# Masked graph attention with ELU, residual and layer normalisation

A Trainium2 kernel in raw Bass, and a series of changes to it. Each change is traced through the code, then its result is given.

The kernel splits the 32 row tiles into groups given by `SIZES`; for each group the GpSimd queue loads adjacency halves into a ring of `RING` mask slots, and VectorE clamps them and searches each row for its largest neighbour score, from which `make_diag` builds a per-row shift. For each of 32 entity blocks TensorE's `turn` puts the turned, shifted mask in one of three PSUM slots `X`, ScalarE's `relus` (in the last group VectorE's `leaky_last`) fills a `leaky` slot, VectorE's `exponents` adds both into a `wts` slot, ScalarE's `weights` applies Exp in place, and TensorE's `weigh` accumulates the result in `acc`. While group g runs, VectorE searches the masks of group g + 1 on the schedule of `searched`, and GpSimd's `finish` calls, placed between and after the loads, complete group g - 1; VectorE's `finish_last` completes the last group. Explicit semaphores order the engines: `x_done`, `leaky_done`, `z_done`, `w_done` and `w_used` count blocks, while `adj_in`, `mask_done`, `top_done` and `diag_done` order the masks.

## The reference

~~~python
import numpy as np
import jax
import jax.numpy as jnp
def _softmax(x, axis=-1):
    return jax.nn.softmax(x, axis=axis)
def _gelu(x):
    return jax.nn.gelu(x, approximate=True)
def _silu(x):
    return jax.nn.silu(x)
def _sigmoid(x):
    return jax.nn.sigmoid(x)
def _layernorm(x, axis=-1, eps=1e-05):
    m = jnp.mean(x, axis=axis, keepdims=True)
    v = jnp.var(x, axis=axis, keepdims=True)
    return (x - m) / jnp.sqrt(v + eps)
def _scatter_add(tgt, idx, src, axis=0):
    return tgt.at[idx].add(src)
def _segment_sum(src, seg, n):
    return jax.ops.segment_sum(src, seg, n)
kernel_name = 'mk_adj_resnorm_d1_adj_r2_fb9445'
def setup_inputs(seed: int=0):
    np.random.seed(seed)
    _w = jnp.asarray
    def _rec_inputs():
        import jax
        import jax.numpy as jnp
        _gk = jax.random.key(seed)
        x = -9.806e-05 + 1 * jax.random.normal(jax.random.fold_in(_gk, 1), (4096, 64), jnp.float32)
        _w = (1.0 + jnp.arange(4096, dtype=jnp.float32)) ** (-0.5)
        _w = _w / _w.mean()
        _pij = jnp.clip(0.000488281 * _w[:, None] * _w[None, :], 0.0, 1.0)
        _a = jax.random.uniform(jax.random.fold_in(_gk, 2), (4096, 4096)) < _pij
        adj = _a.astype(jnp.int32)
        return (x, adj)
    x, adj = _rec_inputs()
    def _L0_gnn_setup():
        import jax, jax.numpy as jnp
        import numpy as np
        ALPHA = 0.2
        NEG_BIG = -9000000000000000.0
        key = jax.random.key(seed)
        k1, k2, k3, k4, k5 = jax.random.split(key, 5)
        N, M, F_in, F_out = (4096, 4096, 64, 64)
        item_embs = jax.random.normal(k1, (N, F_in), dtype=jnp.float32)
        entity_embs = jax.random.normal(k2, (M, F_in), dtype=jnp.float32)
        adj = jax.random.randint(k3, (N, M), 0, 2, dtype=jnp.int32)
        W = jax.random.normal(k4, (F_in, F_out), dtype=jnp.float32)
        a = jax.random.normal(k5, (2 * F_out, 1), dtype=jnp.float32)
        return {'item_embs': item_embs, 'entity_embs': entity_embs, 'adj': adj, 'W': W, 'a': a}
    _L0_gnn_all = _L0_gnn_setup()
    _L0_gnn_in = {k: v for k, v in _L0_gnn_all.items() if k in ('entity_embs', 'W', 'a')}
    del _L0_gnn_all
    return {'x': x, 'adj': adj, 'L0_gnn_entity_embs': _L0_gnn_in['entity_embs'], 'L0_gnn_W': _L0_gnn_in['W'], 'L0_gnn_a': _L0_gnn_in['a']}
def reference(x, adj, L0_gnn_entity_embs, L0_gnn_W, L0_gnn_a):
    import jax
    import jax.numpy as jnp
    def _L0_gnn_ref(item_embs, entity_embs, adj, W, a):
        import jax, jax.numpy as jnp
        import numpy as np
        ALPHA = 0.2
        NEG_BIG = -9000000000000000.0
        F_out = W.shape[1]
        Wh = item_embs @ W
        We = entity_embs @ W
        a1 = a[:F_out, 0]
        a2 = a[F_out:, 0]
        scores = (Wh @ a1)[:, None] + (We @ a2)[None, :]
        e = jnp.where(scores > 0, scores, ALPHA * scores)
        e = jnp.where(adj > 0, e, NEG_BIG)
        attention = jax.nn.softmax(e, axis=1)
        entity_emb_weighted = attention @ entity_embs
        h_prime = entity_emb_weighted + item_embs
        return jax.nn.elu(h_prime)
    x = _layernorm(x + _L0_gnn_ref(x, L0_gnn_entity_embs, adj, L0_gnn_W, L0_gnn_a), axis=-1)
    return x
_drawn_inputs = setup_inputs
def setup_inputs(seed=0):
    import zlib
    import numpy as np
    out = dict(_drawn_inputs(seed))
    spreads = {}
    factors = {}
    for name, (base, spread) in spreads.items():
        noise = np.random.default_rng([zlib.crc32(name.encode()), seed]).standard_normal(out[name].shape)
        drawn = base * np.exp(spread * noise) if base else spread * noise
        out[name] = jnp.asarray(drawn.astype(out[name].dtype))
    for name, factor in factors.items():
        out[name] = (out[name] * factor).astype(out[name].dtype)
    return out
~~~

## The kernel

This version passes the check below.

~~~python
import numpy as np
import concourse.bass as bass
from concourse import mybir
from contextlib import ExitStack
P = 128
N, M, F = 4096, 4096, 64
SIZES = (5, 8, 8, 7, 4)
T = max(SIZES)
NG = len(SIZES)
TILE0 = [sum(SIZES[:g]) for g in range(NG)]
NT = N // P
NB = M // P
H = M // 2
HB = NB // 2
HALVES = [(g, f, t) for g in range(NG) for f in range(2) for t in range(SIZES[g])]
RING = 28
AHEAD = 4
SLOTS = 4
PARTS = 6
SUM_BLOCKS = 7
LAG = 4
FA = F + 1
ALPHA = 0.2
BIG = 8192.0
EPS = 1e-5
def attention_layernorm(nc, x, adj, ent_blocks, turned_in, weights_in, out):
    fp32, bf16, i32 = mybir.dt.float32, mybir.dt.bfloat16, mybir.dt.int32
    ALU, ACT, AX = mybir.AluOpType, mybir.ActivationFunctionType, mybir.AxisListType
    def rows(a, g):
        part = a[P * TILE0[g]:P * (TILE0[g] + SIZES[g]), :]
        return part.rearrange("(p t) m -> p t m", p=P)
    ctx = ExitStack()
    with ctx:
        def sb(name, shape, dt):
            return ctx.enter_context(nc.sbuf_tensor(name, shape, dt))
        def sem(name):
            return ctx.enter_context(nc.semaphore(name))
        mask = sb("mask", [P, RING, H], bf16)
        qn = sb("qn", [P, M], bf16)
        found = sb("found", [P, H], bf16)
        pb = sb("pb", [P, N], fp32)
        ent_sb = sb("ent_sb", [P, NB, FA], fp32)
        x_sb = sb("x_sb", [P, T, F], fp32)
        leaky = sb("leaky", [P, SLOTS, P * T], fp32)
        wts = sb("wts", [P, SLOTS, P * T], fp32)
        diag = sb("diag", [P, 2, T, P], bf16)
        ident = sb("ident", [P, P], bf16)
        w_sb = sb("w_sb", [F, 2 * F + 2], fp32)
        a_rep = sb("a_rep", [F, 2, P], fp32)
        wa_rep = sb("wa_rep", [P, 2, P], fp32)
        wa2_row = sb("wa2_row", [P, F], fp32)
        onesf = sb("onesf", [P, P], fp32)
        identf = sb("identf", [P, P], fp32)
        acc_sb = sb("acc_sb", [FA, P * T], fp32)
        qcol = sb("qcol", [P, NB], fp32)
        q_hi = sb("q_hi", [P, NB], fp32)
        q_lo = sb("q_lo", [P, NB], fp32)
        pcol = sb("pcol", [P, NT], fp32)
        qm = sb("qm", [P, 2], fp32)
        qg = sb("qg", [P, 2], fp32)
        margin = sb("margin", [P, 1], fp32)
        qabs = sb("qabs", [P, 1], fp32)
        qrange = sb("qrange", [P, 1], fp32)
        qmin_neg = sb("qmin_neg", [P, 1], fp32)
        qmin = sb("qmin", [P, 1], fp32)
        qinv = sb("qinv", [P, 1], fp32)
        qoff = sb("qoff", [P, 1], fp32)
        top = sb("top", [P, 2, NT], fp32)
        empty = sb("empty", [P, NT], fp32)
        st = sb("st", [P, 4, T], fp32)
        ent_sum = sb("ent_sum", [P, FA], fp32)
        h = sb("h", [P, T, FA], fp32)
        e = sb("e", [P, T, F], fp32)
        y = sb("y", [P, T, F], fp32)
        total = sb("total", [P, T], fp32)
        minus1 = sb("minus1", [P, T], fp32)
        mean = sb("mean", [P, T], fp32)
        var = sb("var", [P, T], fp32)
        rstd = sb("rstd", [P, T], fp32)
        mhalf = sb("mhalf", [P, T], fp32)
        y_out = sb("y_out", [P, T, F], fp32)
        ent_wa2 = wts[:, 0:2, :].rearrange("p s (b f) -> p (s b) f", f=F)
        turned = mask[:, RING - 4:RING, :].rearrange("p t m -> p (t m)").bitcast(fp32)
        X = [ctx.enter_context(nc.psum_tensor(f"X{i}", [P, P * T], fp32)) for i in range(3)]
        acc = [ctx.enter_context(nc.psum_tensor(f"acc{i}", [P, 512], fp32)) for i in range(2)]
        bank = [X[i][:, 512 * k:512 * k + 512] for i in range(3) for k in range(2)] + [a[:, :] for a in acc]
        w_in = sem("w_in")
        cols_in = [sem(f"cols_in{k}") for k in range(2)]
        ent_in = sem("ent_in")
        adj_in = [sem(f"adj_in{i}") for i in range(AHEAD)]
        x_in = sem("x_in")
        out_done = sem("out_done")
        ident_done = sem("ident_done")
        const_done = sem("const_done")
        wa_zero = sem("wa_zero")
        wa_mm = sem("wa_mm")
        wa_done = sem("wa_done")
        rep_done = sem("rep_done")
        qcol_step = sem("qcol_step")
        qmax_done = sem("qmax_done")
        q_all = sem("q_all")
        q_step = sem("q_step")
        q_parts = sem("q_parts")
        scale_done = sem("scale_done")
        q_mm = sem("q_mm")
        p_mm = sem("p_mm")
        q_lo_rows = sem("q_lo_rows")
        q_hi_rows = sem("q_hi_rows")
        p_rows = sem("p_rows")
        pcol_mm = sem("pcol_mm")
        pcol_done = sem("pcol_done")
        sum_mm = sem("sum_mm")
        sum_done = sem("sum_done")
        top_done = sem("top_done")
        mask_done = sem("mask_done")
        st_step = sem("st_step")
        diag_done = sem("diag_done")
        x_done = sem("x_done")
        leaky_done = sem("leaky_done")
        leaky_last_done = sem("leaky_last_done")
        z_done = sem("z_done")
        w_done = sem("w_done")
        w_used = sem("w_used")
        acc_free = sem("acc_free")
        sums_done = sem("sums_done")
        sums_free = sem("sums_free")
        ep_step = sem("ep_step")
        att_done = sem("att_done")
        elu_step = sem("elu_step")
        elu_done = sem("elu_done")
        y_done = sem("y_done")
        last_step = sem("last_step")
        last_att_done = sem("last_att_done")
        last_elu_done = sem("last_elu_done")
        last_var_done = sem("last_var_done")
        last_rstd_done = sem("last_rstd_done")
        last_done = sem("last_done")
        block = ctx.enter_context(nc.Block())
        SUMS = LAG + 3
        passes = []
        for g in range(NG):
            passes += [(g, b) for b in range(SUMS)] + [(g - 1, None)] * (g > 0) + [(g, b) for b in range(SUMS, NB)]
        passes.append((NG - 1, None))
        place = {at: n for n, at in enumerate(passes)}
        def slot(g, b):
            return X[place[g, b] % len(X)]
        def searched(g, b):
            return 0 if g + 1 == NG else -(-(b + 1) * 2 * SIZES[g + 1] // NB)
        qneg = top[:, 0, 0:NB]
        def sums_at(t):
            return slice(512 * (t // 4) + FA * (t % 4), 512 * (t // 4) + FA * (t % 4) + FA)
        def cols(g):
            return P * SIZES[g]
        def acc_parts(g):
            return [(a, min(512, cols(g) - 512 * a)) for a in range(-(-cols(g) // 512))]
        def blocks_before(n):
            g, f, _ = HALVES[n]
            return NB * g + HB * (f + 1)
        def halves_before(g):
            return 2 * TILE0[g]
        @block.sync
        def _(sp):
            sp.dma_start(w_sb[:, :], weights_in).then_inc(w_in, 16)
            sp.dma_start(ent_sb[:, :, 0:F], ent_blocks).then_inc(ent_in, 16)
            for k in range(2):
                sp.dma_start(turned[:, H * k:H * k + H], turned_in[:, H * k:H * k + H]).then_inc(cols_in[k], 16)
            sp.dma_start(x_sb[:, 0:SIZES[0], :], rows(x, 0)).then_inc(x_in, 16)
            for g in range(NG):
                if g < NG - 1:
                    sp.wait_ge(y_done, g + 1)
                else:
                    sp.wait_ge(last_done, 1)
                sp.dma_start(rows(out, g), y_out[:, 0:SIZES[g], :]).then_inc(out_done, 16)
                if g + 1 < NG:
                    sp.dma_start(x_sb[:, 0:SIZES[g + 1], :], rows(x, g + 1)).then_inc(x_in, 16)
            sp.wait_ge(out_done, 16 * NG)
        @block.gpsimd
        def _(pool):
            pool.memset(ident[:, :], 0.0).then_inc(ident_done, 1)
            pool.memset(identf[:, :], 0.0).then_inc(ident_done, 1)
            pool.memset(minus1[:, :], -1.0).then_inc(ident_done, 1)
            pool.wait_ge(ident_done, 3)
            pool.affine_select(out=identf[:, :], in_=identf[:, :], compare_op=ALU.not_equal, fill=1.0,
                               base=0, pattern=[[-1, P]], channel_multiplier=1).then_inc(ident_done, 1)
            pool.affine_select(out=ident[:, :], in_=ident[:, :], compare_op=ALU.not_equal, fill=1.0,
                               base=0, pattern=[[-1, P]], channel_multiplier=1).then_inc(ident_done, 1)
            def load(n):
                g, f, t = HALVES[n]
                if n == RING - 4:
                    pool.wait_ge(pcol_mm, 2)
                if n >= RING and (n == RING or blocks_before(n - RING) != blocks_before(n - RING - 1)):
                    pool.wait_ge(x_done, blocks_before(n - RING))
                if n >= AHEAD:
                    pool.wait_ge(mask_done, n - AHEAD + 1)
                pool.dma_start(mask[:, n % RING, :], rows(adj, g)[:, t, H * f:H * f + H]).then_inc(adj_in[n % AHEAD], 16)
            chained = [0]
            def chain(ins):
                chained[0] += 1
                ins.then_inc(ep_step, 1)
                pool.wait_ge(ep_step, chained[0])
            def add_up(total, src, n):
                width = F // 2
                while width:
                    to = e[:, 0:n, 0:width] if width > 1 else total[:, 0:n].unsqueeze(2)
                    chain(pool.tensor_tensor(to, src[:, 0:n, 0:width], src[:, 0:n, width:2 * width], ALU.add))
                    src, width = e, width // 2
            def finish(g, part):
                n = SIZES[g]
                y_g, e_g, x_gr = y[:, 0:n, :], e[:, 0:n, :], x_sb[:, 0:n, :]
                small = lambda a: a[:, 0:n]
                spread = lambda a: a[:, 0:n].unsqueeze(2).to_broadcast([P, n, F])
                if part == 0:
                    h_g, none = h[:, 0:n, 0:F], empty[:, TILE0[g]:TILE0[g] + n]
                    pool.wait_ge(diag_done, g + 1)
                    pool.wait_ge(sum_done, 1)
                    chain(pool.tensor_tensor(e_g, ent_sum[:, 0:F].unsqueeze(1).to_broadcast([P, n, F]),
                                             none.unsqueeze(2).to_broadcast([P, n, F]), ALU.mult))
                    chain(pool.tensor_scalar(small(total), none, float(M), 0.0, ALU.mult, ALU.add))
                    pool.wait_ge(sums_free, g + 1)
                    chain(pool.tensor_tensor(small(total).unsqueeze(2), small(total).unsqueeze(2), h[:, 0:n, F:FA], ALU.add))
                    chain(pool.tensor_tensor(h_g, h_g, e_g, ALU.add))
                    pool.wait_ge(x_in, 16 * (g + 1))
                    chain(pool.tensor_tensor(small(total), small(total), small(minus1), ALU.pow))
                    chain(pool.tensor_tensor(y_g, h_g, spread(total), ALU.mult))
                    pool.tensor_tensor(y_g, y_g, x_gr, ALU.add).then_inc(att_done, 1)
                elif part == 1:
                    pool.wait_ge(elu_done, g + 1)
                    chain(pool.tensor_tensor(y_g, y_g, e_g, ALU.add))
                    chain(pool.tensor_tensor(y_g, y_g, x_gr, ALU.add))
                elif part == 2:
                    add_up(mean, y, n)
                    chain(pool.tensor_scalar(small(mean), small(mean), 1.0 / F, 0.0, ALU.mult, ALU.add))
                elif part == 3:
                    chain(pool.tensor_tensor(y_g, y_g, spread(mean), ALU.subtract))
                    chain(pool.tensor_tensor(e_g, y_g, y_g, ALU.mult))
                elif part == 4:
                    add_up(var, e, n)
                    chain(pool.tensor_scalar(small(var), small(var), 1.0 / F, EPS, ALU.mult, ALU.add))
                    chain(pool.tensor_tensor(small(rstd), small(var), small(mhalf), ALU.pow))
                else:
                    if g >= 1:
                        pool.wait_ge(out_done, 16 * g)
                    pool.tensor_tensor(y_out[:, 0:n, :], y_g, spread(rstd), ALU.mult).then_inc(y_done, 1)
            pool.wait_ge(w_in, 16)
            pool.wait_ge(ent_in, 16)
            for n in range(AHEAD):
                load(n)
            pool.wait_ge(qmax_done, 2)
            pool.partition_all_reduce(qg[:, :], qm[:, :], P, bass.bass_isa.ReduceOp.max).then_inc(q_all, 1)
            parts = []
            for g in range(NG - 1):
                first = halves_before(g + 2) + searched(g + 1, SUMS) - 1 + AHEAD if g + 2 < NG else len(HALVES)
                parts += [(first + (part and part + 1), g, part) for part in range(PARTS)]
            for n in range(AHEAD, len(HALVES)):
                load(n)
                while parts[0][0] == n:
                    finish(*parts.pop(0)[1:])
            for _, g, part in parts:
                finish(g, part)
            n = SIZES[NG - 1]
            pool.wait_ge(last_var_done, 1)
            pool.tensor_tensor(rstd[:, 0:n], var[:, 0:n], mhalf[:, 0:n], ALU.pow).then_inc(last_rstd_done, 1)
        @block.scalar
        def _(act):
            act.wait_ge(const_done, 2)
            act.activation(rstd[:, :], mhalf[:, :], ACT.Exp)
            act.wait_ge(scale_done, 1)
            for c in range(4, 8):
                act.wait_ge(q_mm, c + 1)
                act.activation(qn[:, 512 * c:512 * c + 512], bank[c], ACT.Identity, bias=qoff[:, :],
                               scale=qinv[:, :]).then_inc(q_hi_rows, 1)
            for c in range(8):
                act.wait_ge(p_mm, c + 1)
                act.activation(pb[:, 512 * c:512 * c + 512], bank[c], ACT.Copy,
                               scale=1 - ALPHA).then_inc(p_rows, 1)
            act.wait_ge(p_rows, 8)
            act.wait_ge(q_parts, 1)
            def weights(g, b, c):
                part = wts[:, c, 0:cols(g)]
                act.wait_ge(z_done, NB * g + b + 1)
                act.activation(part, part, ACT.Exp, bias=q_lo[:, bass.ds(b, 1)]).then_inc(w_done, 1)
            def relus(g, b, c):
                act.activation(leaky[:, c, 0:cols(g)], pb[:, P * TILE0[g]:P * TILE0[g] + cols(g)], ACT.Relu,
                               bias=q_hi[:, bass.ds(b, 1)]).then_inc(leaky_done, 1)
            def elu(g):
                y_g, e_g = y[:, 0:SIZES[g], :], e[:, 0:SIZES[g], :]
                act.wait_ge(att_done, g + 1)
                act.activation(e_g, y_g, ACT.Relu, scale=-1.0).then_inc(elu_step, 1)
                act.wait_ge(elu_step, 2 * g + 1)
                act.activation(e_g, e_g, ACT.Exp, scale=-1.0).then_inc(elu_step, 1)
                act.activation(y_g, y_g, ACT.Relu)
                act.wait_ge(elu_step, 2 * g + 2)
                act.activation(e_g, e_g, ACT.Copy, bias=-1.0).then_inc(elu_done, 1)
            def take_acc(g):
                act.wait_ge(w_used, NB * g + NB)
                if g:
                    act.wait_ge(sums_done, g)
                for a, n in acc_parts(g):
                    ins = act.activation(acc_sb[:, 512 * a:512 * a + n], acc[a][0:FA, 0:n], ACT.Copy)
                ins.then_inc(acc_free, 1)
            def take_sums(g):
                act.wait_ge(sums_done, g + 1)
                for k in range(0, SIZES[g], 4):
                    n = min(4, SIZES[g] - k)
                    ins = act.activation(h[:, k:k + n, :].rearrange("p t f -> p (t f)"),
                                         slot(g, None)[:, 128 * k:128 * k + FA * n], ACT.Copy)
                ins.then_inc(sums_free, 1)
            def turns(g, first, last):
                with act.Fori(first, last) as v:
                    for c in range(SLOTS):
                        weights(g, SLOTS * v + c - SLOTS, c)
                        if g < NG - 1:
                            relus(g, SLOTS * v + c, c)
            for g in range(NG):
                by_act = g < NG - 1
                for c in range(SLOTS):
                    if g:
                        weights(g - 1, NB - SLOTS + c, c)
                    if by_act:
                        relus(g, c, c)
                if g:
                    take_acc(g - 1)
                turns(g, 1, 2)
                if g:
                    take_sums(g - 1)
                turns(g, 2, 4)
                if g:
                    elu(g - 1)
                turns(g, 4, NB // SLOTS)
            for c in range(SLOTS):
                weights(NG - 1, NB - SLOTS + c, c)
            take_acc(NG - 1)
            act.wait_ge(last_att_done, 1)
            e_last = e[:, 0:SIZES[NG - 1], :]
            act.activation(e_last, e_last, ACT.Exp).then_inc(last_elu_done, 1)
        @block.vector
        def _(dve):
            def clamp(n):
                part = mask[:, n % RING, :]
                dve.wait_ge(adj_in[n % AHEAD], 16 * (n // AHEAD + 1))
                dve.tensor_scalar(part, part, 1.0, 0.0, ALU.min, ALU.max).then_inc(mask_done, 1)
            dve.memset(onesf[:, :], 1.0).then_inc(const_done, 1)
            dve.memset(mhalf[:, :], -0.5).then_inc(const_done, 1)
            dve.memset(wa_rep[:, :, :], 0.0).then_inc(wa_zero, 1)
            dve.memset(ent_sb[:, :, F:FA], 1.0).then_inc(const_done, 1)
            dve.wait_ge(const_done, 1)
            dve.wait_ge(w_in, 16)
            dve.tensor_tensor(a_rep[:, :, :], onesf[0:F, :].unsqueeze(1).to_broadcast([F, 2, P]),
                              w_sb[:, 2 * F:2 * F + 2].unsqueeze(2).to_broadcast([F, 2, P]), ALU.mult).then_inc(rep_done, 1)
            dve.wait_ge(wa_mm, 1)
            dve.wait_ge(wa_zero, 1)
            dve.tensor_copy(wa_rep[0:F, 0, :], bank[0][0:F, P:2 * P]).then_inc(wa_done, 1)
            dve.tensor_copy(wa_rep[F:2 * F, 1, :], bank[0][F:2 * F, 0:P]).then_inc(wa_done, 1)
            dve.tensor_copy(wa2_row[:, :], bank[0][:, 2 * P:2 * P + F]).then_inc(wa_done, 1)
            dve.wait_ge(wa_done, 3)
            dve.wait_ge(ent_in, 16)
            dve.tensor_tensor(ent_wa2[:, :, :], ent_sb[:, :, 0:F], wa2_row[:, :].unsqueeze(1).to_broadcast([P, NB, F]),
                              ALU.mult).then_inc(qcol_step, 1)
            dve.wait_ge(qcol_step, 1)
            dve.tensor_reduce(qcol[:, :], ent_wa2[:, :, :], AX.X, ALU.add).then_inc(qcol_step, 1)
            dve.wait_ge(qcol_step, 2)
            dve.tensor_reduce(qm[:, 0:1], qcol[:, :], AX.X, ALU.max).then_inc(qmax_done, 1)
            dve.tensor_scalar(qneg, qcol[:, :], -1.0, None, ALU.mult).then_inc(q_step, 1)
            dve.wait_ge(q_step, 1)
            dve.tensor_reduce(qm[:, 1:2], qneg, AX.X, ALU.max).then_inc(qmax_done, 1)
            dve.tensor_scalar(q_hi[:, :], qcol[:, :], 1 - ALPHA, None, ALU.mult)
            dve.tensor_scalar(q_lo[:, :], qcol[:, :], ALPHA, None, ALU.mult).then_inc(q_parts, 1)
            dve.wait_ge(q_all, 1)
            dve.tensor_tensor(qabs[:, :], qg[:, 0:1], qg[:, 1:2], ALU.max)
            dve.tensor_tensor(qrange[:, :], qg[:, 0:1], qg[:, 1:2], ALU.add).then_inc(q_step, 1)
            dve.wait_ge(q_step, 2)
            dve.tensor_scalar(margin[:, :], qrange[:, :], 0.01, 1e-6, ALU.mult, ALU.add).then_inc(q_step, 1)
            dve.wait_ge(q_step, 3)
            dve.scalar_tensor_tensor(margin[:, :], qabs[:, :], 1e-4, margin[:, :], ALU.mult, ALU.add).then_inc(q_step, 1)
            dve.wait_ge(q_step, 4)
            dve.tensor_tensor(qmin_neg[:, :], qg[:, 1:2], margin[:, :], ALU.add)
            dve.scalar_tensor_tensor(qrange[:, :], margin[:, :], 2.0, qrange[:, :], ALU.mult, ALU.add).then_inc(q_step, 1)
            dve.wait_ge(q_step, 5)
            dve.reciprocal(qinv[:, :], qrange[:, :]).then_inc(q_step, 1)
            dve.tensor_scalar(qmin[:, :], qmin_neg[:, :], -1.0, None, ALU.mult)
            dve.wait_ge(q_step, 6)
            dve.tensor_tensor(qoff[:, :], qmin_neg[:, :], qinv[:, :], ALU.mult).then_inc(scale_done, 1)
            clamp(0)
            for i in range(2):
                dve.wait_ge(q_mm, 2 * i + 2)
                dve.tensor_scalar(qn[:, 1024 * i:1024 * i + 1024], X[i][:, :], qmin_neg[:, :], qinv[:, :], ALU.add,
                                  ALU.mult).then_inc(q_lo_rows, 1)
            dve.wait_ge(q_lo_rows, 2)
            def search(n):
                if n + 1 < len(HALVES):
                    clamp(n + 1)
                g, f, t = HALVES[n]
                dve.wait_ge(mask_done, n + 1)
                if n:
                    dve.wait_ge(top_done, n)
                dve.tensor_tensor_reduce(out=found[:, :], in0=mask[:, n % RING, :], in1=qn[:, H * f:H * f + H],
                                         scale=1.0, scalar=0.0, op0=ALU.mult, op1=ALU.max,
                                         accum_out=top[:, f, TILE0[g] + t:TILE0[g] + t + 1]).then_inc(top_done, 1)
            def make_diag(g):
                m = SIZES[g]
                s = slice(TILE0[g], TILE0[g] + m)
                n = 6 * g
                dve.wait_ge(top_done, halves_before(g) + 2 * m)
                dve.tensor_tensor(st[:, 3, 0:m], top[:, 0, s], top[:, 1, s], ALU.max).then_inc(st_step, 1)
                dve.wait_ge(st_step, n + 1)
                dve.tensor_scalar(empty[:, s], st[:, 3, 0:m], 0.0, None, ALU.is_le)
                dve.tensor_scalar(st[:, 0, 0:m], st[:, 3, 0:m], qrange[:, :], qmin[:, :], ALU.mult, ALU.add).then_inc(st_step, 1)
                dve.wait_ge(st_step, n + 2)
                dve.tensor_tensor(st[:, 1, 0:m], st[:, 0, 0:m], pcol[:, s], ALU.add).then_inc(st_step, 1)
                dve.wait_ge(st_step, n + 3)
                dve.tensor_scalar(st[:, 2, 0:m], st[:, 1, 0:m], 0.0, 1 - ALPHA, ALU.max, ALU.mult).then_inc(st_step, 1)
                dve.wait_ge(st_step, n + 4)
                dve.scalar_tensor_tensor(st[:, 2, 0:m], st[:, 0, 0:m], ALPHA, st[:, 2, 0:m], ALU.mult, ALU.add).then_inc(st_step, 1)
                dve.wait_ge(st_step, n + 5)
                dve.tensor_scalar(st[:, 3, 0:m], st[:, 2, 0:m], -1.0, BIG, ALU.mult, ALU.add).then_inc(st_step, 1)
                dve.wait_ge(st_step, n + 6)
                dve.tensor_tensor(diag[:, g % 2, 0:m], ident[:, :].unsqueeze(1).to_broadcast([P, m, P]),
                                  st[:, 3, 0:m].unsqueeze(2).to_broadcast([P, m, P]), ALU.mult).then_inc(diag_done, 1)
            def leaky_last(b):
                g = NG - 1
                dve.wait_ge(z_done, NB * g + b - SLOTS + 1)
                dve.tensor_scalar(leaky[:, b % SLOTS, 0:cols(g)], pb[:, P * TILE0[g]:P * TILE0[g] + cols(g)],
                                  q_hi[:, b:b + 1], 0.0, ALU.add, ALU.max).then_inc(leaky_last_done, 1)
            def exponents(g, b):
                i, n = NB * g + b, cols(g)
                if i >= SLOTS:
                    dve.wait_ge(w_used, i - SLOTS + 1)
                dve.wait_ge(x_done, i + 1)
                if g < NG - 1:
                    dve.wait_ge(leaky_done, i + 1)
                else:
                    dve.wait_ge(leaky_last_done, b + 1)
                dve.scalar_tensor_tensor(wts[:, i % SLOTS, 0:n], slot(g, b)[:, 0:n], -BIG, leaky[:, i % SLOTS, 0:n],
                                         ALU.add, ALU.add).then_inc(z_done, 1)
            def finish_last():
                g, n = NG - 1, SIZES[NG - 1]
                y_g, e_g, x_gr = y[:, 0:n, :], e[:, 0:n, :], x_sb[:, 0:n, :]
                spread = lambda a: a[:, 0:n].unsqueeze(2).to_broadcast([P, n, F])
                chained = [0]
                def chain(ins):
                    chained[0] += 1
                    ins.then_inc(last_step, 1)
                    dve.wait_ge(last_step, chained[0])
                dve.wait_ge(y_done, g)
                dve.wait_ge(sums_done, g + 1)
                for t in range(n):
                    row = TILE0[g] + t
                    ins = dve.scalar_tensor_tensor(h[:, t, :], ent_sum[:, :], empty[:, row:row + 1],
                                                   slot(g, None)[:, sums_at(t)], ALU.mult, ALU.add)
                chain(ins)
                chain(dve.reciprocal(total[:, 0:n], h[:, 0:n, F]))
                dve.wait_ge(x_in, 16 * (g + 1))
                chain(dve.tensor_tensor(y_g, h[:, 0:n, 0:F], spread(total), ALU.mult))
                chain(dve.tensor_tensor(y_g, y_g, x_gr, ALU.add))
                dve.tensor_scalar(e_g, y_g, 0.0, None, ALU.min).then_inc(last_att_done, 1)
                chain(dve.scalar_tensor_tensor(y_g, y_g, 0.0, x_gr, ALU.max, ALU.add))
                dve.wait_ge(last_elu_done, 1)
                chain(dve.scalar_tensor_tensor(y_g, e_g, -1.0, y_g, ALU.add, ALU.add))
                chain(dve.tensor_reduce(mean[:, 0:n], y_g, AX.X, ALU.add))
                chain(dve.scalar_tensor_tensor(y_g, spread(mean), -1.0 / F, y_g, ALU.mult, ALU.add))
                chain(dve.tensor_tensor(e_g, y_g, y_g, ALU.mult))
                chain(dve.tensor_reduce(var[:, 0:n], e_g, AX.X, ALU.add))
                dve.tensor_scalar(var[:, 0:n], var[:, 0:n], 1.0 / F, EPS, ALU.mult, ALU.add).then_inc(last_var_done, 1)
                dve.wait_ge(last_rstd_done, 1)
                dve.wait_ge(out_done, 16 * g)
                dve.tensor_tensor(y_out[:, 0:n, :], y_g, spread(rstd), ALU.mult).then_inc(last_done, 1)
            def supertile(g):
                if g == NG - 1:
                    leaky_last(0)
                for b in range(NB):
                    for n in range(searched(g, b - 1), searched(g, b)):
                        search(halves_before(g + 1) + n)
                        if n == 2 * SIZES[g + 1] - 1:
                            make_diag(g + 1)
                    if g == NG - 1 and b + 1 < NB:
                        leaky_last(b + 1)
                    exponents(g, b)
            for n in range(2 * SIZES[0]):
                if n == SIZES[0]:
                    dve.wait_ge(q_hi_rows, 4)
                search(n)
            dve.wait_ge(pcol_mm, 1)
            dve.tensor_copy(pcol[:, 0:SIZES[0]], acc[0][:, 512 - NT:512 - NT + SIZES[0]]).then_inc(pcol_done, 1)
            dve.wait_ge(pcol_done, 1)
            make_diag(0)
            dve.wait_ge(pcol_mm, 2)
            dve.tensor_copy(pcol[:, SIZES[0]:NT], acc[1][:, 512 - NT + SIZES[0]:512]).then_inc(pcol_done, 1)
            dve.wait_ge(sum_mm, 1)
            dve.tensor_reduce(ent_sum[:, :], acc[1][:, 0:FA * SUM_BLOCKS].rearrange("p (b f) -> p f b", f=FA),
                              AX.X, ALU.add).then_inc(sum_done, 1)
            for g in range(NG):
                supertile(g)
            finish_last()
        @block.tensor
        def _(pe):
            pe.wait_ge(w_in, 16)
            pe.wait_ge(rep_done, 1)
            pe.matmul(bank[0][:, 0:2 * P], w_sb[:, 0:2 * F], a_rep[:, :, :].rearrange("f k m -> f (k m)"), start=True, stop=True)
            pe.matmul(bank[0][:, 2 * P:2 * P + F], a_rep[:, 1, :], w_sb[:, 0:F], start=True, stop=True).then_inc(wa_mm, 1)
            pe.wait_ge(wa_done, 3)
            for c in range(8):
                if c % 4 == 0:
                    pe.wait_ge(cols_in[c // 4], 16)
                pe.matmul(bank[c], wa_rep[:, 0, :], turned[:, 512 * c:512 * c + 512], start=True, stop=True).then_inc(q_mm, 1)
            for c in range(8):
                if c < 4:
                    pe.wait_ge(q_lo_rows, c // 2 + 1)
                else:
                    pe.wait_ge(q_hi_rows, c - 3)
                pe.matmul(bank[c], wa_rep[:, 1, :], turned[:, 512 * c:512 * c + 512], start=True, stop=True).then_inc(p_mm, 1)
            def p_cols(a, first, last):
                for t in range(first, last):
                    ins = pe.matmul(acc[a][:, 512 - NT + t:512 - NT + t + 1], turned[:, P * t:P * t + P], wa_rep[:, 1, 0:1], start=True, stop=True)
                ins.then_inc(pcol_mm, 1)
            pe.wait_ge(p_rows, 7)
            p_cols(0, 0, SIZES[0])
            pe.wait_ge(p_rows, 8)
            pe.wait_ge(ent_in, 16)
            pe.wait_ge(const_done, 3)
            for b in range(0, NB, SUM_BLOCKS):
                k = min(SUM_BLOCKS, NB - b)
                ins = pe.matmul(acc[1][:, 0:FA * k], onesf[:, :], ent_sb[:, b:b + k, :].rearrange("p b f -> p (b f)"),
                                start=(b == 0), stop=(b + k >= NB))
            ins.then_inc(sum_mm, 1)
            p_cols(1, SIZES[0], NT)
            pe.wait_ge(pcol_done, 1)
            pe.wait_ge(ident_done, 5)
            def slot_free(g, b):
                n = place[g, b] - len(X)
                if n >= 0:
                    before, block = passes[n]
                    if block is None:
                        pe.wait_ge(sums_free, before + 1)
                    else:
                        pe.wait_ge(z_done, NB * before + block + 1)
            def turn(g, b):
                first = halves_before(g) + SIZES[g] * (b // HB)
                slot_free(g, b)
                for t in range(SIZES[g]):
                    ins = pe.matmul(slot(g, b)[:, P * t:P * t + P],
                                    mask[:, (first + t) % RING, P * (b % HB):P * (b % HB) + P],
                                    diag[:, g % 2, t, :], start=True, stop=True)
                ins.then_inc(x_done, 1)
            def weigh(g, b):
                i = NB * g + b
                pe.wait_ge(w_done, i + 1)
                if g and b == 0:
                    pe.wait_ge(acc_free, g)
                for a, n in acc_parts(g):
                    ins = pe.matmul(acc[a][0:FA, 0:n], ent_sb[:, b, :], wts[:, i % SLOTS, 512 * a:512 * a + n],
                                    start=(b == 0), stop=(b == NB - 1))
                ins.then_inc(w_used, 1)
            def turn_back(g):
                pe.wait_ge(acc_free, g + 1)
                slot_free(g, None)
                for t in range(SIZES[g]):
                    ins = pe.transpose(slot(g, None)[:, sums_at(t)],
                                       acc_sb[:, P * t:P * t + P], identf[0:FA, 0:FA])
                ins.then_inc(sums_done, 1)
            for g in range(NG):
                pe.wait_ge(diag_done, g + 1)
                for b in range(NB):
                    turn(g, b)
                    if g and b == SUMS - 1:
                        turn_back(g - 1)
                    if b >= LAG:
                        weigh(g, b - LAG)
                    elif g:
                        weigh(g - 1, NB + b - LAG)
            for b in range(NB - LAG, NB):
                weigh(NG - 1, b)
            turn_back(NG - 1)
def kernel(x, adj, L0_gnn_entity_embs, L0_gnn_W, L0_gnn_a):
    import concourse.bacc as bacc
    from concourse.bass_utils import run_bass_kernel_spmd
    x, adj, ent = np.asarray(x), np.asarray(adj), np.asarray(L0_gnn_entity_embs)
    w, a = np.asarray(L0_gnn_W), np.asarray(L0_gnn_a)
    parts = [x[P * a:P * (a + n)].reshape(P, n, F).transpose(2, 1, 0).reshape(F, P * n) for a, n in zip(TILE0, SIZES)]
    xT = np.concatenate(parts, axis=1)
    ent_blocks = ent.reshape(NB, P, F).transpose(1, 0, 2)
    turned_in = np.concatenate([ent.T, xT], axis=0)
    weights_in = np.concatenate([w.T, w.T, a.reshape(2, F).T], axis=1)
    arrays = {"x": x, "adj": adj, "ent_blocks": ent_blocks, "turned_in": turned_in, "weights_in": weights_in}
    arrays = {k: np.ascontiguousarray(v) for k, v in arrays.items()}
    nc = bacc.Bacc("TRN2", target_bir_lowering=False, num_devices=1)
    args = {k: nc.dram_tensor(f"{k}_dram", v.shape, mybir.dt.from_np(v.dtype), kind="ExternalInput").ap()
            for k, v in arrays.items()}
    out = nc.dram_tensor("out_dram", (N, F), mybir.dt.float32, kind="ExternalOutput").ap()
    attention_layernorm(nc, **args, out=out)
    r = run_bass_kernel_spmd(nc, [{f"{k}_dram": v for k, v in arrays.items()}], core_ids=[0])
    return r.results[0]["out_dram"]
~~~

## The check

Each version is built for the chip and then run in the instruction-level simulator with its race detector on. The run must end, and the outputs must be finite and agree with the reference within bounds. A version can fail by a data race (a PSUM bank conflict among them), a semaphore race, a deadlock, NaN or inf, wrong values, a read of memory that it has not written, or a refusal by the build. The simulator fills memory that was never written with NaN and refuses most reads of bytes that still belong to an earlier tile.

## Change 1, to the kernel above

~~~diff
--- before.py
+++ after.py
@@ -4,7 +4,7 @@
 from contextlib import ExitStack
 P = 128
 N, M, F = 4096, 4096, 64
-SIZES = (5, 8, 8, 7, 4)
+SIZES = (4, 8, 8, 7, 5)
 T = max(SIZES)
 NG = len(SIZES)
 TILE0 = [sum(SIZES[:g]) for g in range(NG)]
@@ -13,12 +13,14 @@
 H = M // 2
 HB = NB // 2
 HALVES = [(g, f, t) for g in range(NG) for f in range(2) for t in range(SIZES[g])]
-RING = 28
+RING = 26
 AHEAD = 4
-SLOTS = 4
+SLOTS = 5
 PARTS = 6
 SUM_BLOCKS = 7
-LAG = 4
+ACT_FIRST, ACT_LAST = 5, 3
+AHEAD_LEAKY = 4
+LAG = 5
 FA = F + 1
 ALPHA = 0.2
 BIG = 8192.0
@@ -113,6 +115,7 @@
         sum_done = sem("sum_done")
         top_done = sem("top_done")
         mask_done = sem("mask_done")
+        act_mask_done = sem("act_mask_done")
         st_step = sem("st_step")
         diag_done = sem("diag_done")
         x_done = sem("x_done")
@@ -153,6 +156,13 @@
             return P * SIZES[g]
         def acc_parts(g):
             return [(a, min(512, cols(g) - 512 * a)) for a in range(-(-cols(g) // 512))]
+        def by_act(n):
+            g = HALVES[n][0]
+            return n >= ACT_FIRST if g == 0 else n % 2 == 1 if g == 1 else n % 4 == 3 if g <= ACT_LAST else False
+        def masks_of(act_ones, n):
+            return sum(by_act(m) == act_ones for m in range(n + 1))
+        def mask_made(engine, n):
+            engine.wait_ge(act_mask_done if by_act(n) else mask_done, masks_of(by_act(n), n))
         def blocks_before(n):
             g, f, _ = HALVES[n]
             return NB * g + HB * (f + 1)
@@ -191,7 +201,7 @@
                 if n >= RING and (n == RING or blocks_before(n - RING) != blocks_before(n - RING - 1)):
                     pool.wait_ge(x_done, blocks_before(n - RING))
                 if n >= AHEAD:
-                    pool.wait_ge(mask_done, n - AHEAD + 1)
+                    mask_made(pool, n - AHEAD)
                 pool.dma_start(mask[:, n % RING, :], rows(adj, g)[:, t, H * f:H * f + H]).then_inc(adj_in[n % AHEAD], 16)
             chained = [0]
             def chain(ins):
@@ -275,13 +285,17 @@
                                scale=1 - ALPHA).then_inc(p_rows, 1)
             act.wait_ge(p_rows, 8)
             act.wait_ge(q_parts, 1)
-            def weights(g, b, c):
-                part = wts[:, c, 0:cols(g)]
+            def signs(n):
+                part = mask[:, n % RING, :]
+                act.wait_ge(adj_in[n % AHEAD], 16 * (n // AHEAD + 1))
+                act.activation(part, part, ACT.Sign).then_inc(act_mask_done, 1)
+            def weights(g, b):
+                part = wts[:, (NB * g + b) % SLOTS, 0:cols(g)]
                 act.wait_ge(z_done, NB * g + b + 1)
-                act.activation(part, part, ACT.Exp, bias=q_lo[:, bass.ds(b, 1)]).then_inc(w_done, 1)
-            def relus(g, b, c):
-                act.activation(leaky[:, c, 0:cols(g)], pb[:, P * TILE0[g]:P * TILE0[g] + cols(g)], ACT.Relu,
-                               bias=q_hi[:, bass.ds(b, 1)]).then_inc(leaky_done, 1)
+                act.activation(part, part, ACT.Exp, bias=q_lo[:, b:b + 1]).then_inc(w_done, 1)
+            def relus(g, b):
+                act.activation(leaky[:, (NB * g + b) % SLOTS, 0:cols(g)], pb[:, P * TILE0[g]:P * TILE0[g] + cols(g)], ACT.Relu,
+                               bias=q_hi[:, b:b + 1]).then_inc(leaky_done, 1)
             def elu(g):
                 y_g, e_g = y[:, 0:SIZES[g], :], e[:, 0:SIZES[g], :]
                 act.wait_ge(att_done, g + 1)
@@ -305,30 +319,28 @@
                     ins = act.activation(h[:, k:k + n, :].rearrange("p t f -> p (t f)"),
                                          slot(g, None)[:, 128 * k:128 * k + FA * n], ACT.Copy)
                 ins.then_inc(sums_free, 1)
-            def turns(g, first, last):
-                with act.Fori(first, last) as v:
-                    for c in range(SLOTS):
-                        weights(g, SLOTS * v + c - SLOTS, c)
-                        if g < NG - 1:
-                            relus(g, SLOTS * v + c, c)
+            for n in range(halves_before(1)):
+                if by_act(n):
+                    signs(n)
             for g in range(NG):
-                by_act = g < NG - 1
-                for c in range(SLOTS):
-                    if g:
-                        weights(g - 1, NB - SLOTS + c, c)
-                    if by_act:
-                        relus(g, c, c)
-                if g:
-                    take_acc(g - 1)
-                turns(g, 1, 2)
-                if g:
-                    take_sums(g - 1)
-                turns(g, 2, 4)
-                if g:
-                    elu(g - 1)
-                turns(g, 4, NB // SLOTS)
-            for c in range(SLOTS):
-                weights(NG - 1, NB - SLOTS + c, c)
+                for b in range(NB):
+                    if g and b == AHEAD_LEAKY:
+                        take_acc(g - 1)
+                    if g and b == 8:
+                        take_sums(g - 1)
+                    if g and b == 16:
+                        elu(g - 1)
+                    for n in range(searched(g, b - 1), searched(g, b)):
+                        if by_act(halves_before(g + 1) + n):
+                            signs(halves_before(g + 1) + n)
+                    if b >= AHEAD_LEAKY:
+                        weights(g, b - AHEAD_LEAKY)
+                    elif g:
+                        weights(g - 1, NB + b - AHEAD_LEAKY)
+                    if g < NG - 1:
+                        relus(g, b)
+            for b in range(NB - AHEAD_LEAKY, NB):
+                weights(NG - 1, b)
             take_acc(NG - 1)
             act.wait_ge(last_att_done, 1)
             e_last = e[:, 0:SIZES[NG - 1], :]
@@ -387,10 +399,10 @@
                                   ALU.mult).then_inc(q_lo_rows, 1)
             dve.wait_ge(q_lo_rows, 2)
             def search(n):
-                if n + 1 < len(HALVES):
+                if n + 1 < len(HALVES) and not by_act(n + 1):
                     clamp(n + 1)
                 g, f, t = HALVES[n]
-                dve.wait_ge(mask_done, n + 1)
+                mask_made(dve, n)
                 if n:
                     dve.wait_ge(top_done, n)
                 dve.tensor_tensor_reduce(out=found[:, :], in0=mask[:, n % RING, :], in1=qn[:, H * f:H * f + H],
@@ -419,7 +431,7 @@
             def leaky_last(b):
                 g = NG - 1
                 dve.wait_ge(z_done, NB * g + b - SLOTS + 1)
-                dve.tensor_scalar(leaky[:, b % SLOTS, 0:cols(g)], pb[:, P * TILE0[g]:P * TILE0[g] + cols(g)],
+                dve.tensor_scalar(leaky[:, (NB * g + b) % SLOTS, 0:cols(g)], pb[:, P * TILE0[g]:P * TILE0[g] + cols(g)],
                                   q_hi[:, b:b + 1], 0.0, ALU.add, ALU.max).then_inc(leaky_last_done, 1)
             def exponents(g, b):
                 i, n = NB * g + b, cols(g)
~~~

The change alters SIZES, RING, SLOTS and LAG, unrolls the ScalarE loop with AHEAD_LEAKY, and gives some masks to a Sign activation counted by act_mask_done. Two things are to be checked: whether every reader and reloader of a mask half waits on the semaphore and count of the engine that made it, and whether relus refills a leaky slot only after the exponents call that read it.

`signs(n)` increments `act_mask_done` and `clamp(n)` increments `mask_done`, each in ascending n; ScalarE takes 5, 6, 7, 9, 11 and so on. `mask_made` picks the semaphore by `by_act(n)` and the count by `masks_of`: half 8 needs `mask_done` 6 (halves 0–4 and 8), half 9 needs `act_mask_done` 4. `search(n)` awaits half n and `load(n)` awaits half n - 4. `turn` follows `diag_done`, which follows all searches of its group, and a reload follows `x_done`. `load(34)` awaits 48, that is `turn(1, 15)`, and `clamp(34)` comes only at block 18 of group 1, `signs(35)` at block 22. Every reader follows the right engine, and no load is needed too early.

With i = `NB * g + b`, `relus` fills slot i % 5, last read by exponents i - 5. The `weights` call before it, for i - 4, awaits `z_done` i - 3, which covers exponents through i - 4. `exponents` awaits `w_used` i - 4, whose weigh i - 5 follows turn i, and turn i needs no exponents later than i - 2. Both hold without a circle.

Verdict: it passes the check.

Result: the version passed the check.

## Change 2, on top of change 1

~~~diff
--- before.py
+++ after.py
@@ -13,13 +13,13 @@
 H = M // 2
 HB = NB // 2
 HALVES = [(g, f, t) for g in range(NG) for f in range(2) for t in range(SIZES[g])]
-RING = 26
+RING = 28
 AHEAD = 4
-SLOTS = 5
+SLOTS = 4
 PARTS = 6
 SUM_BLOCKS = 7
 ACT_FIRST, ACT_LAST = 5, 3
-AHEAD_LEAKY = 4
+AHEAD_LEAKY = 5
 LAG = 5
 FA = F + 1
 ALPHA = 0.2
~~~

The change sets RING to 28, SLOTS to 4 and AHEAD_LEAKY to 5, leaving LAG at 5. Two things are to be checked: whether the z_done count awaited before relus(g, b) covers the exponents call that last read the same leaky slot, and whether the w_used count that exponents awaits can be reached with weigh running LAG blocks behind turn.

Let i = `NB * g + b`. `relus` writes leaky slot i % 4, which `exponents` number i - 4 was the last to read. Covering that read takes `z_done` i - 3. The `weights` call before it is for block i - 5 and awaits only i - 4.

In group 0 the gap is wider. For b = 0 to 4 the test `b >= AHEAD_LEAKY` is false and g is 0, so no `weights` call is made. `relus(0, 4)` therefore writes slot 0, filled by `relus(0, 0)`, with no wait on `z_done`. The only ScalarE wait between them is in `signs(9)`, on `adj_in`, and that load does not depend on `exponents`. The second write to slot 0 is ordered neither after the first nor after the read by `exponents(0, 0)`.

`exponents` i awaits `w_used` i - 3, so weigh i - 4. TensorE reaches it after turn i + 1, which needs no exponents later than i - 1, so that wait can be met. The refill of `leaky` is a data race.

Verdict: it fails with a data race.

Result: the version failed with a data race.

~~~text
RaceCondition: Single-core race (core 0)
WRITE(leaky) without proper synchronization with prior op WRITE(leaky) which is Activation instruction #17, but this WRITE is only synchronized with Activation instructions through #14.
Prior Instruction I-489 : ACT Activation out=[dt.float32@leaky_set:[[4096, 128], [1, 512]]] in=[dt.float32@pb_set:[[4096, 128], [1, 512]], dt.float32@q_hi_set:[[32, 128], [1, 1]], 1, 0] func=ActivationFunctionType.Relu  update:S[leaky_done]++1
Current Instruction I-495 : ACT Activation out=[dt.float32@leaky_set:[[4096, 128], [1, 512]]] in=[dt.float32@pb_set:[[4096, 128], [1, 512]], dt.float32@q_hi_set+4:[[32, 128], [1, 1]], 1, 0] func=ActivationFunctionType.Relu  update:S[leaky_done]++1
~~~

## Change 3, on top of change 1

~~~diff
--- before.py
+++ after.py
@@ -13,14 +13,13 @@
 H = M // 2
 HB = NB // 2
 HALVES = [(g, f, t) for g in range(NG) for f in range(2) for t in range(SIZES[g])]
-RING = 26
+RING = 28
 AHEAD = 4
-SLOTS = 5
+SLOTS = 4
 PARTS = 6
 SUM_BLOCKS = 7
 ACT_FIRST, ACT_LAST = 5, 3
-AHEAD_LEAKY = 4
-LAG = 5
+LAG = 4
 FA = F + 1
 ALPHA = 0.2
 BIG = 8192.0
@@ -290,11 +289,11 @@
                 act.wait_ge(adj_in[n % AHEAD], 16 * (n // AHEAD + 1))
                 act.activation(part, part, ACT.Sign).then_inc(act_mask_done, 1)
             def weights(g, b):
-                part = wts[:, (NB * g + b) % SLOTS, 0:cols(g)]
+                part = wts[:, b % SLOTS, 0:cols(g)]
                 act.wait_ge(z_done, NB * g + b + 1)
                 act.activation(part, part, ACT.Exp, bias=q_lo[:, b:b + 1]).then_inc(w_done, 1)
             def relus(g, b):
-                act.activation(leaky[:, (NB * g + b) % SLOTS, 0:cols(g)], pb[:, P * TILE0[g]:P * TILE0[g] + cols(g)], ACT.Relu,
+                act.activation(leaky[:, b % SLOTS, 0:cols(g)], pb[:, P * TILE0[g]:P * TILE0[g] + cols(g)], ACT.Relu,
                                bias=q_hi[:, b:b + 1]).then_inc(leaky_done, 1)
             def elu(g):
                 y_g, e_g = y[:, 0:SIZES[g], :], e[:, 0:SIZES[g], :]
@@ -324,22 +323,22 @@
                     signs(n)
             for g in range(NG):
                 for b in range(NB):
-                    if g and b == AHEAD_LEAKY:
+                    if g and b == SLOTS:
                         take_acc(g - 1)
-                    if g and b == 8:
+                    if g and b == 2 * SLOTS:
                         take_sums(g - 1)
-                    if g and b == 16:
+                    if g and b == 4 * SLOTS:
                         elu(g - 1)
                     for n in range(searched(g, b - 1), searched(g, b)):
                         if by_act(halves_before(g + 1) + n):
                             signs(halves_before(g + 1) + n)
-                    if b >= AHEAD_LEAKY:
-                        weights(g, b - AHEAD_LEAKY)
+                    if b >= SLOTS:
+                        weights(g, b - SLOTS)
                     elif g:
-                        weights(g - 1, NB + b - AHEAD_LEAKY)
+                        weights(g - 1, NB + b - SLOTS)
                     if g < NG - 1:
                         relus(g, b)
-            for b in range(NB - AHEAD_LEAKY, NB):
+            for b in range(NB - SLOTS, NB):
                 weights(NG - 1, b)
             take_acc(NG - 1)
             act.wait_ge(last_att_done, 1)
@@ -431,7 +430,7 @@
             def leaky_last(b):
                 g = NG - 1
                 dve.wait_ge(z_done, NB * g + b - SLOTS + 1)
-                dve.tensor_scalar(leaky[:, (NB * g + b) % SLOTS, 0:cols(g)], pb[:, P * TILE0[g]:P * TILE0[g] + cols(g)],
+                dve.tensor_scalar(leaky[:, b % SLOTS, 0:cols(g)], pb[:, P * TILE0[g]:P * TILE0[g] + cols(g)],
                                   q_hi[:, b:b + 1], 0.0, ALU.add, ALU.max).then_inc(leaky_last_done, 1)
             def exponents(g, b):
                 i, n = NB * g + b, cols(g)
~~~

The change sets RING to 28 and SLOTS and LAG to 4, replaces AHEAD_LEAKY by SLOTS, and indexes wts and leaky by b % SLOTS in weights, relus and leaky_last. Two things are to be checked: whether b % SLOTS names the slot that exponents and weigh take from NB * g + b, and whether the z_done wait in weights protects the leaky slot that relus next overwrites.

`exponents` and `weigh` use (`NB * g + b`) % `SLOTS`. `NB` is 32 and `SLOTS` is 4, and 32g is a multiple of 4 for every g, so this equals b % 4. `weights`, `relus` and `leaky_last` therefore name the same `wts` and `leaky` slots as the other two in all five groups.

With i = `NB * g + b`, the leaky slot that `relus` fills was last read by exponents i - 4. `weights` for block i - 4 stands just before it and awaits `z_done` i - 3, which means exponents 0 to i - 4. For b below 4 in a later group the call is `weights(g - 1, 28 + b)`, again block i - 4; in group 0 the first four slots are new. `leaky_last` awaits `z_done` i - 3 itself.

`exponents` awaits `w_used` i - 3, and weigh i - 4 follows turn i in the same step of TensorE's loop because `LAG` is 4. `take_acc(g - 1)` at b = 4 needs the weigh after `turn(g, 3)`, whose slot `exponents(g, 0)` frees; `relus(g, 0)` is already issued.

Verdict: it passes the check.

Result: the version passed the check.

## Change 4, on top of change 1

~~~diff
--- before.py
+++ after.py
@@ -18,8 +18,8 @@
 SLOTS = 5
 PARTS = 6
 SUM_BLOCKS = 7
-ACT_FIRST, ACT_LAST = 5, 3
-AHEAD_LEAKY = 4
+ACT_FIRST, ACT_LAST = 5, 1
+AHEAD_LEAKY = 5
 LAG = 5
 FA = F + 1
 ALPHA = 0.2
~~~

The change lowers ACT_LAST to 1, so ScalarE makes masks only for the first two groups, and raises AHEAD_LEAKY to 5. Two things are to be checked: whether weights(g, b - AHEAD_LEAKY) awaits the exponents call that last read the leaky slot relus(g, b) fills, and whether take_acc at b == AHEAD_LEAKY can get its w_used count without needing later ScalarE work.

With i = `NB * g + b`, `relus` writes leaky slot i % 5, last read by exponents i - 5. `weights` for block i - 5 stands before it and awaits `z_done` i - 4, which means exponents 0 to i - 5. That is exactly the read in question. For i from 0 to 4 the five slots are new, and for b below 5 in a later group the call is `weights(g - 1, 27 + b)`, the same distance.

`take_acc(g - 1)` at b = 5 awaits `w_used` 32g. The last Exp of group g - 1, block 31, was issued at b = 4. Its weigh follows `turn(g, 4)`, which needs `exponents(g, 1)`. That needs `relus(g, 1)`, issued at b = 1, and `w_used` through block 28 of group g - 1, whose weigh follows `turn(g, 1)` and whose Exp was issued at b = 1.

From group 1 on, the searches concern groups 2 and later, whose masks `by_act` now gives to `clamp`, so VectorE awaits no later `signs`. Nothing closes a circle.

Verdict: it passes the check.

Result: the version passed the check.

## Change 5, to the kernel above

~~~diff
--- before.py
+++ after.py
@@ -4,7 +4,7 @@
 from contextlib import ExitStack
 P = 128
 N, M, F = 4096, 4096, 64
-SIZES = (5, 8, 8, 7, 4)
+SIZES = (8, 8, 8, 5, 3)
 T = max(SIZES)
 NG = len(SIZES)
 TILE0 = [sum(SIZES[:g]) for g in range(NG)]
~~~

The change regroups the 32 row tiles from SIZES (5, 8, 8, 7, 4) to (8, 8, 8, 5, 3). Two things are to be checked: whether each load into a mask slot, including those over turned, follows that slot's last reader without a circular wait, and whether the pool's parts list places each finish call where the loads still to come are not needed to release it.

`halves_before` is 0, 16, 32, 48, 58. `load(24)` starts on the slots under `turned` and awaits `pcol_mm` 2, which follows the last matmul reading it; TensorE matmuls complete in program order (the Trainium skill, "TensorE: Matmul & The Clock Gate"). Before that point VectorE clamps no half beyond 16. Loads 28–35 await `x_done` 16, 36–43 await 32, 44–51 await 48, 52–59 await 64, 60–63 await 80. Each count covers the turns of the half replaced, and `diag_done` puts its searches before them. Halves 28 and 44 are first clamped at block 22 of groups 0 and 1, when block 15 of that group has been turned.

`first` is 39, 54, 63, 64. `finish(0, 0)` awaits `sums_free` 1, which needs `exponents(1, 4)` and so clamps through half 35; load 39 is out. `finish(0, 1)`, after load 41, awaits `elu_done` 1, which needs `exponents(1, 11)` and clamps through 38. Group 1's first two calls follow loads 54 and 56 and need clamps through 50 and 52. `finish(1, 2)` to `finish(1, 5)` follow loads 57 to 60 and await no engine but the output DMA of group 0; the calls of groups 2 and 3 come after load 63, the last.

Verdict: it passes the check.

Result: the version passed the check.

## Change 6, on top of change 1

~~~diff
--- before.py
+++ after.py
@@ -290,11 +290,11 @@
                 act.wait_ge(adj_in[n % AHEAD], 16 * (n // AHEAD + 1))
                 act.activation(part, part, ACT.Sign).then_inc(act_mask_done, 1)
             def weights(g, b):
-                part = wts[:, (NB * g + b) % SLOTS, 0:cols(g)]
+                part = wts[:, b % SLOTS, 0:cols(g)]
                 act.wait_ge(z_done, NB * g + b + 1)
                 act.activation(part, part, ACT.Exp, bias=q_lo[:, b:b + 1]).then_inc(w_done, 1)
             def relus(g, b):
-                act.activation(leaky[:, (NB * g + b) % SLOTS, 0:cols(g)], pb[:, P * TILE0[g]:P * TILE0[g] + cols(g)], ACT.Relu,
+                act.activation(leaky[:, b % SLOTS, 0:cols(g)], pb[:, P * TILE0[g]:P * TILE0[g] + cols(g)], ACT.Relu,
                                bias=q_hi[:, b:b + 1]).then_inc(leaky_done, 1)
             def elu(g):
                 y_g, e_g = y[:, 0:SIZES[g], :], e[:, 0:SIZES[g], :]
@@ -431,7 +431,7 @@
             def leaky_last(b):
                 g = NG - 1
                 dve.wait_ge(z_done, NB * g + b - SLOTS + 1)
-                dve.tensor_scalar(leaky[:, (NB * g + b) % SLOTS, 0:cols(g)], pb[:, P * TILE0[g]:P * TILE0[g] + cols(g)],
+                dve.tensor_scalar(leaky[:, b % SLOTS, 0:cols(g)], pb[:, P * TILE0[g]:P * TILE0[g] + cols(g)],
                                   q_hi[:, b:b + 1], 0.0, ALU.add, ALU.max).then_inc(leaky_last_done, 1)
             def exponents(g, b):
                 i, n = NB * g + b, cols(g)
~~~

The change makes weights, relus and leaky_last index wts and leaky by b % SLOTS, with SLOTS at 5 and exponents and weigh unchanged. Two things are to be checked: whether relus and leaky_last fill the leaky slot that exponents reads in every group, and whether weights applies Exp to the wts slot that exponents wrote and weigh will read.

`exponents` reads leaky slot (32g + b) % 5, while `relus` and `leaky_last` fill b % 5. They agree in group 0. In group 1 the offset is 32 % 5 = 2: `relus(1, 0)` fills slot 0, and `exponents(1, 0)` reads slot 2. Slot 0 at that moment belongs to block 30 of group 0, since 30 % 5 is 0; `relus(0, 30)` wrote it and `exponents(0, 30)` is to read it.

At b = 0 of group 1 the only wait before `relus(1, 0)` is in `weights(0, 28)`, for `z_done` 29. That covers exponents 0 to 28. Block 30's read would need `z_done` 31. The new write to slot 0 is thus ordered neither after the write by `relus(0, 30)` nor after the read that follows it.

`weights(1, 0)` likewise applies Exp to `wts` slot 0 while `exponents` wrote and `weigh` reads slot 2. That call comes at b = 4, four steps after `relus(1, 0)`, so the data race on `leaky` is met first.

Verdict: it fails with a data race.

Result: the version failed with a data race.

~~~text
RaceCondition: Single-core race (core 0)
WRITE(leaky) without proper synchronization with prior op WRITE(leaky) which is Activation instruction #82, but this WRITE is only synchronized with Activation instructions through #77.
Prior Instruction I-589 : ACT Activation out=[dt.float32@leaky_set:[[5120, 128], [1, 512]]] in=[dt.float32@pb_set:[[4096, 128], [1, 512]], dt.float32@q_hi_set+30:[[32, 128], [1, 1]], 1, 0] func=ActivationFunctionType.Relu  update:S[leaky_done]++1
Current Instruction I-595 : ACT Activation out=[dt.float32@leaky_set:[[5120, 128], [1, 1024]]] in=[dt.float32@pb_set+512:[[4096, 128], [1, 1024]], dt.float32@q_hi_set:[[32, 128], [1, 1]], 1, 0] func=ActivationFunctionType.Relu  update:S[leaky_done]++1
~~~

## Change 7, on top of change 4

~~~diff
--- before.py
+++ after.py
@@ -290,11 +290,11 @@
                 act.wait_ge(adj_in[n % AHEAD], 16 * (n // AHEAD + 1))
                 act.activation(part, part, ACT.Sign).then_inc(act_mask_done, 1)
             def weights(g, b):
-                part = wts[:, (NB * g + b) % SLOTS, 0:cols(g)]
+                part = wts[:, b % SLOTS, 0:cols(g)]
                 act.wait_ge(z_done, NB * g + b + 1)
                 act.activation(part, part, ACT.Exp, bias=q_lo[:, b:b + 1]).then_inc(w_done, 1)
             def relus(g, b):
-                act.activation(leaky[:, (NB * g + b) % SLOTS, 0:cols(g)], pb[:, P * TILE0[g]:P * TILE0[g] + cols(g)], ACT.Relu,
+                act.activation(leaky[:, b % SLOTS, 0:cols(g)], pb[:, P * TILE0[g]:P * TILE0[g] + cols(g)], ACT.Relu,
                                bias=q_hi[:, b:b + 1]).then_inc(leaky_done, 1)
             def elu(g):
                 y_g, e_g = y[:, 0:SIZES[g], :], e[:, 0:SIZES[g], :]
@@ -431,7 +431,7 @@
             def leaky_last(b):
                 g = NG - 1
                 dve.wait_ge(z_done, NB * g + b - SLOTS + 1)
-                dve.tensor_scalar(leaky[:, (NB * g + b) % SLOTS, 0:cols(g)], pb[:, P * TILE0[g]:P * TILE0[g] + cols(g)],
+                dve.tensor_scalar(leaky[:, b % SLOTS, 0:cols(g)], pb[:, P * TILE0[g]:P * TILE0[g] + cols(g)],
                                   q_hi[:, b:b + 1], 0.0, ALU.add, ALU.max).then_inc(leaky_last_done, 1)
             def exponents(g, b):
                 i, n = NB * g + b, cols(g)
~~~

The change makes weights, relus and leaky_last index by b % SLOTS, in the version with SLOTS and AHEAD_LEAKY at 5. Two things are to be checked: whether the wts slot taken by weights equals the one exponents and weigh derive from NB * g + b, and whether the leaky slots filled by relus and leaky_last are those exponents reads.

`exponents` and `weigh` take `wts` slot (32g + b) % 5, and `weights` takes b % 5. In group 0 they are equal. In group 1 the offset is 2, so `weights(1, 0)` would apply Exp to slot 0 while the exponents lie in slot 2. With `AHEAD_LEAKY` at 5 that call is issued at b = 5 of group 1.

The leaky slots split five steps sooner. `relus(1, 0)`, at b = 0, fills slot 0, though `exponents(1, 0)` reads slot 2. Slot 0 was filled by `relus(0, 30)`, and `exponents(0, 30)` reads it there. The wait before `relus(1, 0)` is in `weights(0, 27)`, for `z_done` 28, which covers exponents 0 to 27. Block 30 needs `z_done` 31.

So ScalarE may overwrite slot 0 while VectorE has yet to take group 0's block 30 from it, and the two writes to the slot have no semaphore between them. This data race on `leaky` precedes the wrong Exp, and `leaky_last` is not reached.

Verdict: it fails with a data race.

Result: the version failed with a data race.

~~~text
RaceCondition: Single-core race (core 0)
WRITE(leaky) without proper synchronization with prior op WRITE(leaky) which is Activation instruction #81, but this WRITE is only synchronized with Activation instructions through #74.
Prior Instruction I-587 : ACT Activation out=[dt.float32@leaky_set:[[5120, 128], [1, 512]]] in=[dt.float32@pb_set:[[4096, 128], [1, 512]], dt.float32@q_hi_set+30:[[32, 128], [1, 1]], 1, 0] func=ActivationFunctionType.Relu  update:S[leaky_done]++1
Current Instruction I-593 : ACT Activation out=[dt.float32@leaky_set:[[5120, 128], [1, 1024]]] in=[dt.float32@pb_set+512:[[4096, 128], [1, 1024]], dt.float32@q_hi_set:[[32, 128], [1, 1]], 1, 0] func=ActivationFunctionType.Relu  update:S[leaky_done]++1
~~~

## Change 8, on top of change 1

~~~diff
--- before.py
+++ after.py
@@ -431,7 +431,7 @@
             def leaky_last(b):
                 g = NG - 1
                 dve.wait_ge(z_done, NB * g + b - SLOTS + 1)
-                dve.tensor_scalar(leaky[:, (NB * g + b) % SLOTS, 0:cols(g)], pb[:, P * TILE0[g]:P * TILE0[g] + cols(g)],
+                dve.tensor_scalar(leaky[:, b % SLOTS, 0:cols(g)], pb[:, P * TILE0[g]:P * TILE0[g] + cols(g)],
                                   q_hi[:, b:b + 1], 0.0, ALU.add, ALU.max).then_inc(leaky_last_done, 1)
             def exponents(g, b):
                 i, n = NB * g + b, cols(g)
~~~

The change makes leaky_last alone pick its leaky slot by b % SLOTS; relus, weights, exponents and weigh keep NB * g + b. Two things are to be checked: whether the slot leaky_last writes in the last group is the one exponents reads for the same block, and whether its z_done wait covers the previous reader of the slot it overwrites.

In the last group g is 4, and `exponents` reads leaky slot (128 + b) % 5. 128 % 5 is 3, so `exponents(4, 0)` reads slot 3. `leaky_last(0)` now writes slot 0. The slot differs for every block of the group.

`leaky_last(0)` awaits `z_done` 128 - 5 + 1 = 124, which covers exponents 0 to 123. That count fits slot 3, last read by number 123. Slot 0 was last read by number 125, `exponents(3, 29)`, and needs `z_done` 126. `exponents(3, 31)`, earlier on VectorE, awaited `x_done` 128; `turn(3, 31)` waited for exponents 124, so that path reaches 124 and no further. The read of slot 0 by number 125 has no awaited count before the write.

`leaky_last(0)` is issued ahead of `exponents(4, 0)`, so this data race on `leaky` is met before the slot mismatch. On a chip the mismatch alone does harm: block 0 of the last group would take group 3's block 27 values from slot 3.

Verdict: it fails with a data race.

Result: the version failed with a data race.

~~~text
RaceCondition: Single-core race (core 0)
WRITE(leaky) without proper synchronization with prior op READ(leaky) which is DVE instruction #369, but this WRITE is only synchronized with DVE instructions through #368.
Prior Instruction I-1936 : DVE TensorScalarPtr wait:S[leaky_done]>=126 out=[dt.float32@wts_set:[[5120, 128], [1, 896]]] in=[dt.float32@X2_set:[[1024, 128], [1, 896]], -8192, dt.float32@leaky_set:[[5120, 128], [1, 896]]] op0=AluOpType.add reverse0=False op1=AluOpType.add reverse1=False apply_transpose=False is_tensor_scalar_addr=False is_scalar_tensor_tensor=True is_tensor_tensor_scan=False negate_second_output=False  update:S[z_done]++1
[cut]
~~~
